# A change to a kernel

A Trainium2 kernel in raw Bass. Each change is traced through the code before it is run; then its result is given, and at the end why.

## The inputs

From the reference program:

~~~python
kernel_name = 'mk_seq_preln_d1_jaxref_r4_1ec1fd'
~~~

The reference program's inputs, by name, type and shape:

~~~text
L0_attn_u: float32 [2, 4096, 256]
L0_attn_W_in: float32 [4640, 256]
L0_attn_conv_w: float32 [4352, 4]
L0_attn_conv_b: float32 [4352]
L0_attn_z_bias: float32 [256]
L0_attn_D: float32 [32]
L0_attn_W_out: float32 [256, 256]
L0_ffn_weight: float32 [256, 256]
L0_ffn_bias: float32 [256]
L0_ffn_delta_w: float32 [256, 8]
L0_ffn_delta_act: float32 [1]
~~~

## The kernel

This version passes the check below. Parts that the changes do not touch are left out, as marked.

~~~python
from contextlib import ExitStack
import concourse.bass as bass
from concourse import mybir
ALU = mybir.AluOpType
ACT = mybir.ActivationFunctionType
F32, F16, BF16, I32 = mybir.dt.float32, mybir.dt.float16, mybir.dt.bfloat16, mybir.dt.int32
AX = mybir.AxisListType
P = 128
D = 256
KT = D // P
NH = 32
HD = D // NH
NS = 64
T = 512
Q = 64
NC = T // Q
NSUB = T // P
NP = NH // 2
HALO = 4
HT = T // 2
# ... lines 21 to 33 left out
W_X, W_Z = NP, NP + 1
# ... lines 35 to 37 left out
class Steps:
    def __init__(self, sem, names, lead=0):
        self.sem, self.names, self.lead = sem, names.split(), lead
    def after(self, name, turn):
        return (turn + self.lead) * len(self.names) + self.names.index(name) + 1
    def turns(self, n):
        return (n + self.lead) * len(self.names)
class Dmas:
    def __init__(self, sem):
        self.sem = sem
    def done(self, n):
        return n * 16 + 16
def build(nc, u, w_in, conv_w, conv_b, z_bias, d_skip, w_out, f_w, f_b, f_dw, f_da, constf, constb, out):
    NB, L, _ = u.shape
    BPB = L // T
    NBLK = NB * BPB
# ... lines 54 to 56 left out
    with ExitStack() as ctx:
        def sb(name, shape, dt=F32):
            return ctx.enter_context(nc.sbuf_tensor(name, shape, dt))
        def sem(name):
            return ctx.enter_context(nc.semaphore(name))
        cs_d = nc.dram_tensor("cs_d", [NBLK, NH, 3, T], BF16).ap()
        ecs_d = nc.dram_tensor("ecs_d", [NBLK, NH, T], F32).ap()
        yd_d = nc.dram_tensor("yd_d", [NBLK, D, T], F32).ap()
        yo_d = nc.dram_tensor("yo_d", [NBLK, NP, P, P], F32).ap()
        CF = sb("CF", [P, constf.shape[1]])
# ... lines 67 to 69 left out
        MK4 = sb("MK4", [P, NP, NSUB])
# ... lines 71 to 73 left out
        WALL = sb("WALL", [P, NP + 2, 2, KT, 2, P], F16)
        WA = sb("WA", [P, KT, 2, P], F16)
        PAR = sb("PAR", [P, NP + 1, 2, 5])
        UNDO = sb("UNDO", [P, 40])
        ZB = sb("ZB", [P, 2])
        DSK = sb("DSK", [P, 2])
        WOT = sb("WOT", [P, 2, D])
        WQT = sb("WQT", [P, KT, 3, D], BF16)
        FBP = sb("FBP", [3, D], BF16)
# ... lines 83 to 89 stand in the diff
        GZ = [sb(f"GZ{e}", [P, 2, T]) for e in range(2)]
        ZS = sb("ZS", [P, 2, T])
        XD = sb("XD", [P, NSUB, NH * 32])
        XW = sb("XW", [P, NSUB, NH * 32])
        WDT = [sb(f"WDT{e}", [P, NSUB, NH]) for e in range(2)]
        AB = sb("AB", [P, 10, P])
        CSP = sb("CSP", [P, 3, P], BF16)
        DM = sb("DM", [P, NP, NSUB, 2])
        D0 = sb("D0", [P, NP, 2 * HD, CS])
        SCR = sb("SCR", [P, NP, 2 * HD, CS])
        BTK = sb("BTK", [P, NSUB, P])
# ... lines 101 to 103 left out
        RS = [sb(f"RS{e}", [KD, NC, Q], BF16) for e in range(2)]
        RM = [sb(f"RM{e}", [KD, NC, 2 * Q], BF16) for e in range(2)]
        YDO = sb("YDO", [P, 4, 2, HT])
# ... lines 107 to 113 stand in the diff
        XQ = sb("XQ", [P, 2 * D], BF16)
        XQT = sb("XQT", [P, 2 * KT, P], BF16)
        POW = sb("POW", [P, NSUB])
# ... lines 117 to 120 left out
        UC = EU[:, 2 * T:4 * T].rearrange("p (s d) -> p s d", s=NSUB)
        XR = [XRB[:, 0, :], XRB[:, 1, :]]
        WRB = [YDO[:, :, :, :].rearrange("p a b t -> p (a b t)").rearrange("p (n d) -> p n d", d=D),
               EU[:, :].rearrange("p (n d) -> p n d", d=D)]
        CWR = sb("CWR", [P, NP + 1, 2, 5])
# ... lines 126 to 131 left out
        FB = GZ[1][0:1, 0, 0:D]
        FBS = sb("FBS", [1, 3, D], BF16)
# ... lines 134 to 152 left out
        w_dve = Steps(sem("w_dve"), "max floor expo scale undo par")
        w_act = Steps(sem("w_act"), "scaled")
        t_pe = Steps(sem("t_pe"), "t")
        t_act = Steps(sem("t_act"), "high", lead=2)
        t_dve = Steps(sem("t_dve"), "low", lead=2)
        o_dve = Steps(sem("o_dve"), "wout amax floor expo inv step inv2 xs clip bits clamp up q wq wq2 wq3 "
                                    "p1 r1 p2 r2 p3")
# ... lines 160 to 167 stand in the diff
        a_pool = Steps(sem("a_pool"), "xw0 xw gz", lead=1)
        h_pe = Steps(sem("h_pe"), "xt d0", lead=1)
        h_act = Steps(sem("h_act"), "xd d0", lead=1)
        h_pool = Steps(sem("h_pool"), "xw0 xw xs", lead=1)
        f_pe = Steps(sem("f_pe"), "b c", lead=3)
        f_act = Steps(sem("f_act"), "b3 b2 c3 c2", lead=3)
        f_dve = Steps(sem("f_dve"), "b0 b1 c0 c1", lead=3)
        f_pool = Steps(sem("f_pool"), "b c", lead=3)
        b_pe = Steps(sem("b_pe"), "t s n d", lead=2)
        b_act = Steps(sem("b_act"), "btk lm", lead=2)
        b_dve = Steps(sem("b_dve"), "carry scan", lead=2)
# ... lines 179 to 190 stand in the diff
        def at(i):
            return bass.ds(i, 1)
        def conv_turn(b, v, last):
# ... lines 194 to 198 left out
        def run_blocks(engine, body):
            body(0, 0, c=False, tail=False)
            body(1, 1, tail=False)
            if UNROLLED:
                for b in range(2, NBLK - 2):
                    body(b, b % 2)
            else:
                with engine.Fori(0, (NBLK - 4) // 2) as k:
                    for p in range(2):
                        body(k * 2 + 2 + p, p)
            body(NBLK - 2, 0, ln=False)
            body(NBLK - 1, 1, a=False, ln=False)
        @blk.sync
        def _(sync):
            for dmas in (*st_out, st_cs, *st_y):
                sync.sem_inc(dmas.sem, dmas.done(0))
            def load_u(b):
                sync.wait_ge(a_pe.sem, a_pe.after("ut1", b - 1))
                sync.dma_start(LNU[:, :, :], u_v[b]).then_inc(ld_u, 16)
            def load_weights(c):
                if c >= 2:
                    sync.wait_ge(t_pe.sem, t_pe.after("t", 3 if c == 2 else 4 * c - 6))
                dst = WRB[c % 2]
                if c == 0:
                    sync.dma_start(dst[:, 0:2, :], w_in[0:D].rearrange("(t p) d -> p t d", p=P)).then_inc(ld_w[0], 16)
                    sync.dma_start(dst[:, 2:4, :], w_in[CH_Z:CH_Z + D].rearrange("(t p) d -> p t d", p=P)
                                   ).then_inc(ld_w[0], 16)
                    for s in range(NSUB):
                        sync.dma_start(dst[s * NH:(s + 1) * NH, 4, :], w_in[CH_A:CH_A + NH]).then_inc(ld_w[0], 16)
# ... lines 228 to 265 left out
            def store_y(b, j, g):
                e = j % 2
                sync.wait_ge(y_act.sem, y_act.after("ysb", g))
# ... lines 269 to 272 left out
            def store_sums(b):
# ... lines 274 to 278 left out
                sync.dma_start(ecs_d[b].rearrange("h (s t) -> s h t", s=NSUB), AB[:, 6, :]).then_inc(st_cs.sem, 16)
            def load_c(b):
# ... lines 281 to 286 left out
                for half in range(2):
                    cols = slice(half * HT, (half + 1) * HT)
                    for ct in range(2):
                        pairs = yo_d[b].rearrange("j (s r) t -> s j r t", s=NSUB)[:, ct * (NP // 2):(ct + 1) * (NP // 2)]
                        for s in range(2):
                            sync.dma_start(YO[half][:, ct, s * P:(s + 1) * P],
                                           pairs[half * 2 + s, :, 0:16, :]).then_inc(ld_y, 16)
                    sync.dma_start(YD[half], yd_d[b].rearrange("(c p) t -> p c t", p=P)[:, :, cols]).then_inc(ld_y, 16)
                sync.wait_ge(c_dve.sem, c_dve.after("res1", b - 1))
                sync.dma_start(UC, u_v[b]).then_inc(ld_uc, 16)
            def store_c(b, half):
                sync.wait_ge(c_dve.sem, c_dve.after(f"out{half}", b))
                sync.dma_start(out_v[b][half], XR[half].rearrange("p (s d) -> p s d", s=2)).then_inc(st_out[half].sem, 16)
# ... lines 300 to 319 left out
            sync.dma_start(LNU[:, :, :], u_v[0]).then_inc(ld_u, 16)
# ... lines 321 to 361 left out
            for half in range(2):
                sync.wait_ge(st_out[half].sem, st_out[half].done(NBLK))
# ... lines 364 to 370 left out
        def _(dve):
# ... lines 372 to 377 left out
            for steps in (t_dve, a_dve, b_dve, m_dve, c_dve):
                dve.sem_inc(steps.sem, steps.turns(0))
# ... lines 380 to 382 left out
            def l_stats(b, tiles):
                for s in tiles:
                    i = v_.bn_stats(STA[:, s, :], LNU[:, s, :])
                if NSUB - 1 in tiles:
                    i.then_inc(l_dve.sem, 1)
            def l_begin(b):
                dve.wait_ge(ld_u, b * 16 + 16)
            def l_sums(b):
                dve.wait_ge(l_dve.sem, l_dve.after("stats", b))
                for s in range(NSUB):
                    i = v_.bn_aggr(MVA[:, s, :], STA[:, s, :])
# ... lines 394 to 405 stand in the diff
                    dve.wait_ge(w_dve.sem, w_dve.after(name, c))
                amax, rs = WS[:, 0, 0:n], WS[:, 1, 0:n]
# ... lines 408 to 414 left out
                v_.tensor_scalar(rs.bitcast(I32), amax.bitcast(I32), -1.0, float((254 + W_EXP) << 23),
                                 ALU.mult, ALU.add).then_inc(w_dve.sem, 1)
# ... lines 417 to 420 left out
                if c == 0:
                    src, dst, back = CWR[:, W_X], PAR[:, W_X], undo[:, 0:2]
                else:
                    pairs = slice(c * 4 - 4, c * 4)
                    src = CWR[:, pairs].rearrange("p n t k -> p (n t) k")
                    dst = PAR[:, pairs].rearrange("p n t k -> p (n t) k")
# ... lines 427 to 431 left out
            def w_low(i):
                bank = ps[2][:, i % 2, :]
                dve.wait_ge(t_act.sem, t_act.after("high", i))
                if i == 2:
                    v_.tensor_tensor(WA[:, :, 1, :], bank[:, 0:D].rearrange("p (k m) -> p k m", k=KT), WA[:, :, 0, :],
                                     ALU.subtract).then_inc(t_dve.sem, 1)
                else:
                    dst = WALL[:, (W_X, W_Z, None, *range(NP))[i]]
                    v_.tensor_tensor(dst[:, :, :, 1, :], bank.rearrange("p (t k m) -> p t k m", t=2, k=KT),
                                     dst[:, :, :, 0, :], ALU.subtract).then_inc(t_dve.sem, 1)
            def conv_first(tv, tile, pair, dst):
                name = "bc"[tile]
                src = (psB, psC)[tile]
# ... lines 445 to 449 left out
                v_.scalar_tensor_tensor(t, tap(src, 1), par[:, 1:2], t, ALU.mult, ALU.add).then_inc(f_dve.sem, 1)
            def scan(b, j, g):
                if j == 0:
                    dve.wait_ge(a_act.sem, a_act.after("d0", b))
                if j == NP // 2:
                    dve.wait_ge(h_act.sem, h_act.after("d0", b))
                dve.wait_ge(b_pe.sem, b_pe.after("n", g))
                v_.tensor_tensor_scan(SCR[:, j].rearrange("n a c -> n (a c)"), D0[:, j].rearrange("n a c -> n (a c)"),
                                      psN, 0.0, ALU.mult, ALU.add).then_inc(b_dve.sem, 1)
# ... lines 459 to 462 left out
            def masked(g):
                dve.wait_ge(b_pe.sem, b_pe.after("s", g))
                dve.wait_ge(b_act.sem, b_act.after("lm", g))
                v_.tensor_tensor(halves(MM[:, :]), psS, halves(LM[:, :]), ALU.mult).then_inc(m_dve.sem, 1)
            def a_low(b, p, i):
                dve.wait_ge(a_pe.sem, a_pe.after(f"ut{i}", b))
                dve.wait_ge(a_act.sem, a_act.after(f"uh{i}", b))
                cols = slice(HALO + i * HT, HALO + (i + 1) * HT)
                v_.scalar_tensor_tensor(UT[p][:, :, 1, cols], split(psG, HT), U_SCALE, UT[p][:, :, 0, cols],
                                        ALU.mult, ALU.subtract).then_inc(a_dve.sem, 1)
            def a_halo(b, p):
                v_.tensor_scalar(UT[p][:, :, :, 0:HALO], UT[1 - p][:, :, :, T:T + HALO], keep[:, at(b * NP)], None,
                                 ALU.mult).then_inc(a_dve.sem, 1)
# ... lines 476 to 480 left out
            def a_relu(b):
                dve.wait_ge(a_act.sem, a_act.after("abs", b))
                v_.tensor_scalar(AB[:, 0, :], psG[:, 0:P], UNDO[:, 4:5], 0.0, ALU.mult, ALU.max).then_inc(a_dve.sem, 1)
            def a_sums(b):
                then = a_then(b)
                dve.wait_ge(a_act.sem, a_act.after("ln", b))
# ... lines 487 to 500 left out
            def a_chunks(b):
# ... lines 502 to 504 left out
                v_.tensor_tensor(DM[:, :, :, :].rearrange("h j s c -> h (j s) c"), ends,
                                 MK4[:, :, :].rearrange("h j s -> h (j s)").unsqueeze(2).broadcast_to([P, NP * NSUB, 2]),
                                 ALU.mult).then_inc(a_dve.sem, 1)
            def c_then(b):
                def then(ins, name):
                    ins.then_inc(c_dve.sem, 1)
                    dve.wait_ge(c_dve.sem, c_dve.after(name, b))
                return then
            def c_res(b, i):
# ... lines 514 to 516 left out
                v_.tensor_tensor(XR[i], psG, UC[:, 2 * i:2 * i + 2, :].rearrange("p s d -> p (s d)"), ALU.add
                                 ).then_inc(c_dve.sem, 1)
            def c_stats(b, i):
                dve.wait_ge(c_dve.sem, c_dve.after(f"res{i}", b))
                for s in range(2):
                    k = v_.bn_stats(STC[:, i, s, :], XR[i][:, s * D:(s + 1) * D])
                k.then_inc(c_dve.sem, 1)
            def c_sums(b, i):
                dve.wait_ge(c_dve.sem, c_dve.after(f"stats{i}", b))
                for s in range(2):
                    k = v_.bn_aggr(MVC[:, i, s, :], STC[:, i, s, :])
                k.then_inc(c_dve.sem, 1)
                dve.wait_ge(c_dve.sem, c_dve.after(f"aggr{i}", b))
                v_.tensor_scalar(VEC[:, i, :], MVC[:, i, :, 1], EPS, None, ALU.add).then_inc(c_dve.sem, 1)
            q_e, q_inv, q_step = QE[:, 0, :], QE[:, 1, :], QE[:, 2, :]
            def exponents(then, x, src):
                then(v_.tensor_reduce(q_e, split(src), AX.X, ALU.max, apply_absolute_value=True), "amax" + x)
                then(v_.tensor_scalar(q_e, q_e, TINY, None, ALU.max), "floor" + x)
                then(v_.tensor_scalar(q_e.bitcast(I32), q_e.bitcast(I32), EXPONENT, None, ALU.bitwise_and), "expo" + x)
                then(v_.tensor_scalar(q_inv.bitcast(I32), q_e.bitcast(I32), -1.0, float(256 << 23), ALU.mult, ALU.add),
# ... lines 537 to 539 left out
            def clipped(then, x):
                then(v_.tensor_scalar(QX[:, :], QX[:, :], 6.0, -6.0, ALU.min, ALU.max), "clip" + x)
            def round_bits(then, x):
                then(v_.tensor_scalar(QM[:, :].bitcast(I32), QX[:, :].bitcast(I32), EXPONENT, None, ALU.bitwise_and),
                     "bits" + x)
            def round_clamp(then, x):
                then(v_.tensor_scalar(QM[:, :], QM[:, :], 1.0, 4.0, ALU.max, ALU.min), "clamp" + x)
            def round_up(then, x):
# ... lines 548 to 561 stand in the diff
                                                  q_inv.unsqueeze(2).broadcast_to([P, 2 * NQB, QB]),
                                                  ALU.mult, ALU.mult), f"xs{i}")
                clipped(c_then(b), str(i))
            def c_quantised(b, i):
                dve.wait_ge(c_dve.sem, c_dve.after(f"q{i}", b))
# ... lines 567 to 570 left out
                v_.tensor_tensor(split(XQ[:, :]), split(QX[:, :]),
                                 q_step.unsqueeze(2).broadcast_to([P, 2 * NQB, QB]), ALU.mult).then_inc(c_dve.sem, 1)
            def c_out(b, i):
                dve.wait_ge(c_pe.sem, c_pe.after(f"ffn{i}", b))
                v_.tensor_tensor(XR[i], psG, XR[i], ALU.add).then_inc(c_dve.sem, 1)
# ... lines 576 to 578 left out
            def o_scale():
                dve.wait_ge(o_pe.sem, o_pe.after("wout", 0))
                o_then(v_.tensor_copy(WOT[:, :, :], split(psG, D)), "wout")
# ... lines 582 to 615 left out
            def body(b, p, a=True, c=True, tail=True, ln=True):
                g0 = b * NP
                for v in range(SLOTS):
# ... lines 619 to 680 left out
                    if v == 6 and ln:
                        l_begin(b + 2)
                        l_stats(b + 2, (0, 1))
                    if v == 7 and ln:
# ... lines 685 to 702 stand in the diff
                        o_round()
                    if v == 16 and not c:
                        o_parts()
            l_begin(0)
# ... lines 707 to 714 stand in the diff
            a_low(0, 0, 0)
            a_low(0, 0, 1)
            v_.memset(UT[0][:, :, :, 0:HALO], 0.0).then_inc(a_dve.sem, 1)
# ... lines 718 to 729 left out
            l_begin(1)
            l_stats(1, range(NSUB))
            l_sums(1)
# ... lines 733 to 740 stand in the diff
            bias_parts()
            carry(0, 0)
            run_blocks(dve, body)
            scan(NBLK - 1, NP - 1, NG - 1)
            masked(NG - 1)
            c_scale(NBLK - 2, 1)
            round_bits(c_then(NBLK - 2), "1")
            round_clamp(c_then(NBLK - 2), "1")
            round_up(c_then(NBLK - 2), "1")
            round_down(c_then(NBLK - 2), "1")
            c_quantised(NBLK - 2, 1)
            c_out(NBLK - 2, 1)
            t = NBLK - 1
            c_res(t, 0)
# ... lines 755 to 761 stand in the diff
            round_clamp(c_then(t), "0")
            round_up(c_then(t), "0")
# ... lines 764 to 770 stand in the diff
            round_clamp(c_then(t), "1")
            round_up(c_then(t), "1")
# ... lines 773 to 776 left out
        def _(pool):
            g_ = nc.gpsimd
            g_.memset(XW[:], 0.0)
            g_.memset(POW[:], -0.5).then_inc(zeroed, 1)
            for steps in (a_pool, h_pool, c_pool):
                pool.sem_inc(steps.sem, steps.turns(0))
            pool.sem_inc(f_pool.sem, f_pool.turns(-1))
            pool.wait_ge(zeroed, 2)
            def add_taps(tv, tile, dst):
# ... lines 786 to 793 stand in the diff
                x = XD[rows, :, :].rearrange("p s (h w) -> p s h w", w=32)
                w = XW[rows, :, :].rearrange("p s (h w) -> p s h w", w=32)
                return g_.tensor_tensor(w[:, :, heads, half:16:2], x[:, :, heads, half * 16:half * 16 + HD],
                                        WDT[p][rows, :, heads].unsqueeze(3).broadcast_to([Q, NSUB, NH // 2, HD]),
                                        ALU.mult)
            def weigh_halves(steps, b, p, ct):
                weighted(ct, 0, p).then_inc(steps.sem, 1)
                pool.wait_ge(steps.sem, steps.after("xw0", b))
                weighted(ct, 1, p).then_inc(steps.sem, 1)
                pool.wait_ge(steps.sem, steps.after("xw", b))
# ... lines 804 to 808 left out
            def h_weighted(b, p):
                pool.wait_ge(b_pe.sem, b_pe.after("n", b * NP - 1))
                pool.wait_ge(h_act.sem, h_act.after("xd", b))
# ... lines 812 to 818 left out
            def a_gate(b, p, ct):
                if ct == 0:
                    pool.wait_ge(a_act.sem, a_act.after("sig", b))
                i = g_.tensor_tensor(GZ[p][:, ct, :], GZ[p][:, ct, :], ZS[:, ct, :], ALU.mult)
                if ct:
                    i.then_inc(a_pool.sem, 1)
            def c_step(b, name, p, i):
                cols = slice(i * HT, (i + 1) * HT)
                if name == "yo":
                    pool.wait_ge(ld_y, (b + 1) * (Y_DMAS * 16))
                    ins = g_.tensor_tensor(YO[i], YO[i], ECS[:, :, cols], ALU.mult)
                elif name == "yd":
                    pool.wait_ge(c_pool.sem, c_pool.after(f"yo{i}", b))
                    ins = g_.tensor_tensor(YO[i], YO[i], YD[i], ALU.add)
                elif name == "yx":
                    pool.wait_ge(h_pool.sem, h_pool.after("xs", b))
                    pool.wait_ge(c_pool.sem, c_pool.after(f"yd{i}", b))
                    ins = g_.tensor_tensor(YO[i], YO[i], XC[p][:, :, cols], ALU.add)
                else:
                    pool.wait_ge(a_pool.sem, a_pool.after("gz", b))
                    pool.wait_ge(c_pool.sem, c_pool.after(f"yx{i}", b))
                    ins = g_.tensor_tensor(YO[i], YO[i], GZ[p][:, :, cols], ALU.mult)
# ... lines 841 to 850 stand in the diff
                    tv = conv_turn(b, v, not a)
                    if front == "X":
# ... lines 853 to 865 left out
                    if v == 9 and ln:
# ... lines 867 to 905 left out
            for i in range(2):
                for name in ("yo", "yd", "yx", "gate"):
                    c_step(NBLK - 1, name, 1, i)
            for i in range(2):
                c_root(NBLK - 1, i)
        @blk.scalar
        def _(act):
            a_ = nc.scalar
            act.wait_ge(ld_const, N_CONST * 16)
            a_.activation(FS[:, 0, 0:2 * NQB], FDW[:, :, :].rearrange("p a b -> p (a b)"), ACT.Tanh, scale=4.0)
            a_.activation(FS[:, 0, 2 * NQB:], FDA[:, :], ACT.Tanh, scale=4.0).then_inc(o_act.sem, 1)
            act.wait_ge(o_act.sem, o_act.after("tanh", 0))
            a_.activation(FS[:, 2, :], FS[:, 0, :], ACT.Exp, scale=-0.5 * LN2).then_inc(o_act.sem, 1)
            a_.activation(FS[:, 1, :], FS[:, 0, :], ACT.Exp, scale=0.5 * LN2).then_inc(o_act.sem, 1)
            a_.preload_act_table_set("natural_log_exp_and_others")
            for steps in (t_act, a_act, h_act, b_act, y_act, c_act):
                act.sem_inc(steps.sem, steps.turns(0))
            act.sem_inc(f_act.sem, f_act.turns(-1))
            def w_scaled(c, n):
                act.wait_ge(w_dve.sem, w_dve.after("scale", c))
                for i in range(n):
                    k = a_.activation(WRB[c % 2][:, i, :], WRB[c % 2][:, i, :], ACT.Copy, scale=WS[:, 1, i:i + 1])
                k.then_inc(w_act.sem, 1)
            def w_high(i):
                bank = ps[2][:, i % 2, :]
                act.wait_ge(t_pe.sem, t_pe.after("t", i))
                if i == 2:
                    a_.activation(WA[:, :, 0, :], bank[:, 0:D].rearrange("p (k m) -> p k m", k=KT), ACT.Copy
                                  ).then_inc(t_act.sem, 1)
                else:
                    dst = WALL[:, (W_X, W_Z, None, *range(NP))[i]]
                    a_.activation(dst[:, :, :, 0, :].rearrange("p t k m -> p (t k) m"),
                                  bank.rearrange("p (t m) -> p t m", m=P), ACT.Copy).then_inc(t_act.sem, 1)
            def conv_last(tv, tile, pair, dst):
                name = "bc"[tile]
                src = (psB, psC)[tile]
                par = PAR[:, pair, tile, :]
                act.wait_ge(f_pe.sem, f_pe.after(name, tv))
                a_.activation(halves(dst), tap(src, 3), ACT.Identity, bias=par[:, 4:5], scale=par[:, 3:4]
                              ).then_inc(f_act.sem, 1)
            def conv_next(tv, tile, pair):
                name = "bc"[tile]
                src = (psB, psC)[tile]
                par = PAR[:, pair, tile, :]
                act.wait_ge(f_pool.sem, f_pool.after(name, tv - 1))
                a_.activation(halves(TAP[tile][:, :]), tap(src, 2), ACT.Copy, scale=par[:, 2:3]
                              ).then_inc(f_act.sem, 1)
            def b_tokens(g):
                act.wait_ge(b_pe.sem, b_pe.after("t", g))
                a_.activation(BTK[:, :, :].rearrange("p s c -> p (s c)"), psT, ACT.Copy).then_inc(b_act.sem, 1)
            def decays(g):
                act.wait_ge(b_pe.sem, b_pe.after("d", g))
                act.wait_ge(m_dve.sem, m_dve.after("m", g - 1))
                a_.activation(LM[:, :], psT, ACT.Exp).then_inc(b_act.sem, 1)
            def outputs(j, g, n):
                e = j % 2
# ... lines 962 to 967 stand in the diff
                              ).then_inc(a_act.sem, 1)
            def a_abs(b):
                act.wait_ge(a_pe.sem, a_pe.after("a", b))
                a_.activation(AB[:, 1, :], psG[:, 0:P], ACT.Abs, scale=UNDO[:, 4:5]).then_inc(a_act.sem, 1)
            def a_logs(b):
                act.wait_ge(a_act.sem, a_act.after("abs", b))
                a_.activation(AB[:, 2, :], AB[:, 1, :], ACT.Exp, scale=-1.0).then_inc(a_act.sem, 1)
                act.wait_ge(a_act.sem, a_act.after("e", b))
                a_.activation(AB[:, 3, :], AB[:, 2, :], ACT.Ln, bias=1.0).then_inc(a_act.sem, 1)
            def a_decays(b):
                act.wait_ge(a_dve.sem, a_dve.after("tail", b))
                a_.activation(AB[:, 8, :], AB[:, 7, :], ACT.Exp).then_inc(a_act.sem, 1)
                act.wait_ge(st_cs.sem, st_cs.done(b * CS_DMAS))
                a_.activation(AB[:, 6, :], AB[:, 5, :], ACT.Exp).then_inc(a_act.sem, 1)
            def a_weights(b, p):
# ... lines 983 to 985 left out
                a_.activation(WDT[p][:, :, :].rearrange("p s h -> p (s h)"), psG[:, 0:P], ACT.Copy
                              ).then_inc(a_act.sem, 1)
            def decay_rows(ct):
                jobs = slice(ct * (NP // 2), (ct + 1) * (NP // 2))
                src = psG[:, 0:NP // 2 * NC].rearrange("n (j a c) -> n j a c", a=1, c=NC)
# ... lines 991 to 1010 left out
            def h_tokens(b):
# ... lines 1012 to 1014 left out
                token_rows(1).then_inc(h_act.sem, 1)
            def h_rows(b):
                act.wait_ge(b_dve.sem, b_dve.after("scan", b * NP - 1))
                act.wait_ge(h_pe.sem, h_pe.after("d0", b))
                decay_rows(1).then_inc(h_act.sem, 1)
            def a_z(b, p, ct):
                if ct == 0:
                    act.wait_ge(c_pool.sem, c_pool.after("gate1", b - 2) if not isinstance(b, int) or b >= 2 else 1)
                act.wait_ge(a_pe.sem, a_pe.after(f"z{ct}", b))
                a_.activation(halves(GZ[p][:, ct, :]), (psB, psC)[ct][:, :, 0:HT], ACT.Identity, bias=ZB[:, ct:ct + 1],
                              scale=UNDO[:, 2 + ct:3 + ct]).then_inc(a_act.sem, 1)
            def a_exp(b, p):
                act.wait_ge(a_pool.sem, a_pool.after("gz", b - 1))
                act.wait_ge(a_act.sem, a_act.after("z1", b))
                a_.activation(ZS[:, :, :], GZ[p][:, :, :], ACT.Exp, scale=-1.0).then_inc(a_act.sem, 1)
            def a_sigmoid(b):
                act.wait_ge(a_act.sem, a_act.after("ez", b))
                a_.activation(ZS[:, :, :], ZS[:, :, :], ACT.Ln, bias=1.0).then_inc(a_act.sem, 1)
                act.wait_ge(a_act.sem, a_act.after("lz", b))
                a_.activation(ZS[:, :, :], ZS[:, :, :], ACT.Exp, scale=-1.0).then_inc(a_act.sem, 1)
            def c_tokens(b, i):
# ... lines 1036 to 1040 left out
                a_.activation(XQT[:, :, :].rearrange("p k t -> p (k t)"), psGb, ACT.Copy).then_inc(c_act.sem, 1)
            def body(b, p, a=True, c=True, tail=True, ln=True):
                g0 = b * NP
                for v in range(SLOTS):
# ... lines 1045 to 1052 left out
                    if front == "X":
                        if a:
                            if c:
                                act.wait_ge(c_pool.sem, c_pool.after("gate1", b - 1))
# ... lines 1057 to 1078 left out
                    if v == 4:
                        h_rows(b)
                    if v == 5 and a:
# ... lines 1082 to 1087 stand in the diff
                        a_tokens(b + 1)
                    if v == 15 and c:
                        c_tokens(b - 1, 0)
# ... lines 1091 to 1106 left out
                        a_logs(b + 1)
                    if v == 6 and a:
                        a_weights(b + 1, 1 - p)
# ... lines 1110 to 1115 stand in the diff
            a_high(0, 0, 1)
            w_scaled(1, 8)
            a_abs(0)
# ... lines 1119 to 1131 left out
            for i in range(7, 11):
                w_high(i)
            a_z(0, 0, 0)
# ... lines 1135 to 1140 stand in the diff
            w_scaled(4, 8)
            for i in range(15, 19):
                w_high(i)
            act.wait_ge(w_dve.sem, w_dve.after("par", 4))
            run_blocks(act, body)
            b_tokens(NG - 1)
            outputs(NP - 2, NG - 2, (NG // 2 - 1) * YST_DMAS)
# ... lines 1148 to 1153 stand in the diff
        def _(pe):
            mm = nc.tensor.matmul
            pe.wait_ge(ld_const, N_CONST * 16)
            pe.sem_inc(f_pe.sem, f_pe.turns(-1))
            for steps in (h_pe, b_pe, y_pe, c_pe):
                pe.sem_inc(steps.sem, steps.turns(0))
            def transpose(dst, src, idt=None):
                return nc.tensor.transpose(dst, src, (ident if idt is None else idt))
# ... lines 1162 to 1171 left out
            def products(dst, w, utp, cols, quadrant=False):
# ... lines 1173 to 1187 left out
            def tokens(tv, e, g):
                pe.wait_ge(f_pool.sem, f_pool.after("b", tv))
                pe.wait_ge(b_act.sem, b_act.after("lm", g - 1))
# ... lines 1191 to 1193 left out
            def states(b, j, g):
# ... lines 1195 to 1199 left out
                pe.wait_ge(b_act.sem, b_act.after("btk", g))
# ... lines 1201 to 1216 left out
            def scores(tv, e, g):
                pe.wait_ge(f_pool.sem, f_pool.after("c", tv))
                pe.wait_ge(y_act.sem, y_act.after("ysb", g - 1))
# ... lines 1220 to 1227 left out
            def outputs(b, j, g):
# ... lines 1229 to 1231 left out
                if j == NP // 2:
                    pe.wait_ge(h_act.sem, h_act.after("xd", b))
                pe.wait_ge(y_act.sem, y_act.after("ysb", g - 1))
                pe.wait_ge(m_dve.sem, m_dve.after("m", g))
                for half in range(2):
                    for sub in range(NSUB):
                        t = sub * P + half * Q
                        mm(psY[sub * 32:sub * 32 + 16, Q + half * Q:2 * Q + half * Q], SCR[:, j, :, 2 * sub + half],
                           BC[e][:, 1, t:t + Q], start=True, stop=True)
                for hh in range(2):
                    for sub in range(NSUB):
                        base = j * 64 + hh * 24
                        i = mm(psY[sub * 32:(sub + 1) * 32, 0:Q], XD[:, sub, base:base + 32],
# ... lines 1245 to 1251 stand in the diff
                                      LNU[:, i * 2 + s, k * P:(k + 1) * P])
                x.then_inc(a_pe.sem, 1)
            def a_project(b, p):
                pe.wait_ge(a_act.sem, a_act.after("uh1", b))
                pe.wait_ge(a_dve.sem, a_dve.after("ul1", b))
                for s in range(NSUB):
                    i = products(psG[s * NH:(s + 1) * NH, 0:P], WA[:, :, :, 0:NH], UT[p],
                                 slice(HALO + s * P, HALO + (s + 1) * P), quadrant=True)
# ... lines 1260 to 1263 left out
            def decay_ends(ct, steps):
                jobs = slice(ct * (NP // 2), (ct + 1) * (NP // 2))
                mm(psG[:, 0:NP // 2 * NC], SELH[:, :], DM[:, jobs, :, :].rearrange("h j s c -> h (j s c)"),
                   start=True, stop=True).then_inc(steps.sem, 1)
# ... lines 1268 to 1272 left out
            def x_transpose(p, ct, steps):
                for s in range(NSUB):
                    i = transpose(psG[:, s * P:(s + 1) * P], XC[p][:, ct, s * P:(s + 1) * P])
                i.then_inc(steps.sem, 1)
            def c_project(b, i):
                pe.wait_ge(c_pool.sem, c_pool.after(f"gate{i}", b))
# ... lines 1279 to 1283 left out
            def c_transpose(b, i):
                pe.wait_ge(c_dve.sem, c_dve.after(f"xq{i}", b))
# ... lines 1286 to 1288 left out
            def c_linear(b, i):
                pe.wait_ge(c_act.sem, c_act.after(f"xqt{i}", b))
                for s in range(2):
                    dst = psG[:, s * D:(s + 1) * D]
# ... lines 1293 to 1298 left out
            def body(b, p, a=True, c=True, tail=True, ln=True):
                g0 = b * NP
                def first(v):
                    if v == 0 and a:
                        if tail:
                            pe.wait_ge(c_dve.sem, c_dve.after("out0", b - 2))
# ... lines 1305 to 1315 left out
                    if v == 3:
# ... lines 1317 to 1319 left out
                        else:
                            pe.wait_ge(c_dve.sem, c_dve.after("out0", b - 2))
                        pe.wait_ge(f_pool.sem, f_pool.after("c", -1 if first_block(b) else conv_turn(b - 1, 10, False)))
                        x_transpose(p, 1, h_pe)
                    if v == 4:
                        pe.wait_ge(h_act.sem, h_act.after("xd", b))
                        h_rows(b)
                    if v == 9 and c:
                        if tail:
                            pe.wait_ge(c_dve.sem, c_dve.after("out1", b - 2))
# ... lines 1330 to 1333 left out
                    if v == 11 and c:
                        pe.wait_ge(c_dve.sem, c_dve.after("res0", b - 1))
                        c_project(b - 1, 1)
                    if v == 12 and a:
                        if c:
                            pe.wait_ge(c_dve.sem, c_dve.after("res1", b - 1))
# ... lines 1340 to 1346 left out
                    if v == 15 and c:
                        if a:
                            pe.wait_ge(a_act.sem, a_act.after("xd", b + 1))
                        else:
                            pe.wait_ge(c_dve.sem, c_dve.after("res1", b - 1))
# ... lines 1352 to 1363 left out
                def second(v):
                    if v == 5 and a:
                        pe.wait_ge(h_act.sem, h_act.after("d0", b))
                        a_weights(b + 1)
                    if v == 6 and tail:
                        if a:
                            pe.wait_ge(a_act.sem, a_act.after("wdt", b + 1))
                        else:
                            pe.wait_ge(h_act.sem, h_act.after("d0", b))
# ... lines 1373 to 1473 left out
            pe.wait_ge(c_dve.sem, c_dve.after("out0", last - 1))
# ... lines 1475 to 1477 left out
            pe.wait_ge(c_dve.sem, c_dve.after("out1", last - 1))
            c_project(last, 0)
            pe.wait_ge(c_dve.sem, c_dve.after("res0", last))
            c_project(last, 1)
            pe.wait_ge(c_dve.sem, c_dve.after("res1", last))
            c_transpose(last, 0)
            c_linear(last, 0)
            pe.wait_ge(c_dve.sem, c_dve.after("out0", last))
# ... lines 1486 to 1519 left out
        args.append(nc.dram_tensor(name, a.shape, mybir.dt.from_np(a.dtype), kind="ExternalInput").ap())
# ... lines 1521 to 1530 left out
~~~

## The check

Each version is built for the chip and then run in the instruction-level simulator with its race detector on. The run must end, and the outputs must be finite and agree with the reference within bounds. A version can fail by a data race, a semaphore race, a deadlock, NaN or inf, wrong values, a read of memory that it has not written, or a refusal by the build. The simulator fills memory that was never written with NaN and refuses most reads of bytes that still belong to an earlier tile.

## Change 1, to the kernel above

~~~diff
--- before.py
+++ after.py
@@ -83,7 +83,7 @@
         UT = [sb(f"UT{e}", [P, KT, 2, HALO + T], F16) for e in range(2)]
         LNU = sb("LNU", [P, NSUB, D])
         STA, MVA = sb("STA", [P, NSUB, 6]), sb("MVA", [P, NSUB, 2])
-        VEA, RSTDA = sb("VEA", [P, NSUB]), sb("RSTDA", [P, NSUB])
+        VEA, RSTDA, NBA = sb("VEA", [P, NSUB]), sb("RSTDA", [P, NSUB]), sb("NBA", [P, NSUB])
         BC = [sb(f"BC{e}", [P, 2, T]) for e in range(2)]
         TAP = [sb(f"TAP{i}", [P, T]) for i in range(2)]
         XC = [sb(f"XC{e}", [P, 2, T]) for e in range(2)]
@@ -107,7 +107,7 @@
         EU = sb("EU", [P, 4 * T])
         XRB = sb("XRB", [P, 2, 2 * D])
         STC, MVC = sb("STC", [P, 2, 2, 6]), sb("MVC", [P, 2, 2, 2])
-        VEC, RSTDC = sb("VEC", [P, 2, 2]), sb("RSTDC", [P, 2, 2])
+        VEC, RSTDC, NBC = sb("VEC", [P, 2, 2]), sb("RSTDC", [P, 2, 2]), sb("NBC", [P, 2, 2])
         QX = sb("QX", [P, 2 * D])
         QM = sb("QM", [P, 2 * D])
         QE = sb("QE", [P, 3, 2 * NQB])
@@ -160,8 +160,9 @@
         r_dve = Steps(sem("r_dve"), "b1 s1 b2 s2 b3")
         o_act = Steps(sem("o_act"), "tanh down up")
         o_pe = Steps(sem("o_pe"), "wout wq")
-        l_dve = Steps(sem("l_dve"), "stats aggr eps norm0 norm1")
-        l_pool = Steps(sem("l_pool"), "rstd")
+        l_dve = Steps(sem("l_dve"), "stats aggr eps")
+        l_act = Steps(sem("l_act"), "norm0 norm1")
+        l_pool = Steps(sem("l_pool"), "rstd shift")
         a_pe = Steps(sem("a_pe"), "ut0 ut1 a wdt d0 xt z0 z1")
         a_act = Steps(sem("a_act"), "uh0 uh1 abs e ln wd ecs wdt d0 xd z0 z1 ez lz sig", lead=1)
         a_dve = Steps(sem("a_dve"), "ul0 ul1 halo relu dt cs tail p1 r1 p2 r2 p3 dm", lead=1)
@@ -179,12 +180,13 @@
         m_dve = Steps(sem("m_dve"), "m", lead=2)
         y_pe = Steps(sem("y_pe"), "y", lead=2)
         y_act = Steps(sem("y_act"), "ysb", lead=2)
-        c_dve = Steps(sem("c_dve"), "res0 stats0 aggr0 eps0 res1 norm0 amax0 floor0 expo0 inv0 step0 xs0 clip0 stats1 "
-                                    "bits0 clamp0 up0 q0 xq0 aggr1 eps1 norm1 amax1 floor1 expo1 inv1 step1 "
+        c_dve = Steps(sem("c_dve"), "res0 stats0 aggr0 eps0 res1 amax0 floor0 expo0 inv0 step0 xs0 clip0 stats1 "
+                                    "bits0 clamp0 up0 q0 xq0 aggr1 eps1 amax1 floor1 expo1 inv1 step1 "
                                     "out0 xs1 clip1 bits1 clamp1 up1 q1 xq1 out1", lead=1)
         c_act = Steps(sem("c_act"), "xqt0 xqt1", lead=1)
+        n_act = Steps(sem("n_act"), "norm0 norm1", lead=1)
         c_pe = Steps(sem("c_pe"), "wot0 wot1 xqt0 ffn0 xqt1 ffn1", lead=1)
-        c_pool = Steps(sem("c_pool"), "yo0 yd0 yx0 gate0 yo1 yd1 yx1 gate1 rstd0 rstd1", lead=1)
+        c_pool = Steps(sem("c_pool"), "yo0 yd0 yx0 gate0 yo1 yd1 yx1 gate1 rstd0 shift0 rstd1 shift1", lead=1)
         blk = ctx.enter_context(nc.Block())
         N_CONST = 8 + 2 * NSUB + 3
         N_RC = 8
@@ -394,12 +396,6 @@
                 i.then_inc(l_dve.sem, 1)
                 dve.wait_ge(l_dve.sem, l_dve.after("aggr", b))
                 v_.tensor_scalar(VEA[:, :], MVA[:, :, 1], EPS, None, ALU.add).then_inc(l_dve.sem, 1)
-            def l_norm(b, half):
-                dve.wait_ge(l_pool.sem, l_pool.after("rstd", b))
-                for s in (half * 2, half * 2 + 1):
-                    i = v_.tensor_scalar(LNU[:, s, :], LNU[:, s, :], MVA[:, s, 0:1], RSTDA[:, s:s + 1],
-                                         ALU.subtract, ALU.mult)
-                i.then_inc(l_dve.sem, 1)
             def w_scales(c, n):
                 def then(ins, name):
                     ins.then_inc(w_dve.sem, 1)
@@ -548,14 +544,8 @@
                 then(v_.scalar_tensor_tensor(QX[:, :], QM[:, :], MAGIC, QX[:, :], ALU.mult, ALU.add), "up" + x)
             def round_down(then, x):
                 then(v_.scalar_tensor_tensor(QX[:, :], QM[:, :], -MAGIC, QX[:, :], ALU.mult, ALU.add), "q" + x)
-            def c_norm(b, i):
-                dve.wait_ge(c_pool.sem, c_pool.after(f"rstd{i}", b))
-                for s in range(2):
-                    cols = slice(s * D, (s + 1) * D)
-                    k = v_.tensor_scalar(QX[:, cols], XR[i][:, cols], MVC[:, i, s, 0:1], RSTDC[:, i, s:s + 1],
-                                         ALU.subtract, ALU.mult)
-                k.then_inc(c_dve.sem, 1)
-                dve.wait_ge(c_dve.sem, c_dve.after(f"norm{i}", b))
+            def c_exponents(b, i):
+                dve.wait_ge(n_act.sem, n_act.after(f"norm{i}", b))
                 exponents(c_then(b), str(i), QX[:, :])
             def c_scale(b, i):
                 c_then(b)(v_.scalar_tensor_tensor(split(QX[:, :]), split(QX[:, :]), FS[:, 2, 2 * NQB:2 * NQB + 1],
@@ -685,18 +675,14 @@
                         l_stats(b + 2, (2, 3))
                     if v == 8 and ln:
                         l_sums(b + 2)
-                    if v == 9 and ln:
-                        l_norm(b + 2, 0)
-                    if v == 10 and ln:
-                        l_norm(b + 2, 1)
                     if v == 12 and c:
-                        c_norm(b - 1, 0)
+                        c_exponents(b - 1, 0)
                     if v == 14 and c:
                         round_up(c_then(b - 1), "0")
                         round_down(c_then(b - 1), "0")
                         c_quantised(b - 1, 0)
                     if v == 16 and c:
-                        c_norm(b - 1, 1)
+                        c_exponents(b - 1, 1)
                     if v == 7 and not c:
                         o_scale()
                     if v == 11 and not c:
@@ -707,8 +693,6 @@
             l_stats(0, range(NSUB))
             l_sums(0)
             w_scales(0, 5)
-            l_norm(0, 0)
-            l_norm(0, 1)
             w_low(0)
             w_low(1)
             w_low(2)
@@ -733,8 +717,6 @@
             w_scales(3, 8)
             for i in range(11, 15):
                 w_low(i)
-            l_norm(1, 0)
-            l_norm(1, 1)
             w_scales(4, 8)
             for i in range(15, 19):
                 w_low(i)
@@ -755,7 +737,7 @@
             c_stats(t, 0)
             c_sums(t, 0)
             c_res(t, 1)
-            c_norm(t, 0)
+            c_exponents(t, 0)
             c_scale(t, 0)
             c_stats(t, 1)
             round_bits(c_then(t), "0")
@@ -764,7 +746,7 @@
             round_down(c_then(t), "0")
             c_quantised(t, 0)
             c_sums(t, 1)
-            c_norm(t, 1)
+            c_exponents(t, 1)
             c_out(t, 0)
             c_scale(t, 1)
             round_bits(c_then(t), "1")
@@ -786,8 +768,11 @@
                 name = "bc"[tile]
                 pool.wait_ge(f_dve.sem, f_dve.after(name + "1", tv))
                 g_.tensor_tensor(dst, dst, TAP[tile][:, :], ALU.add).then_inc(f_pool.sem, 1)
-            def root(dst, src, steps):
-                g_.tensor_tensor(dst, src, POW[:, 0:src.shape[1]], ALU.pow).then_inc(steps.sem, 1)
+            def root(dst, shift, mean, var, steps, name, turn):
+                g_.tensor_scalar(shift, mean, -1.0, None, ALU.mult)
+                g_.tensor_tensor(dst, var, POW[:, 0:var.shape[1]], ALU.pow).then_inc(steps.sem, 1)
+                pool.wait_ge(steps.sem, steps.after(name, turn))
+                g_.tensor_tensor(shift, shift, dst, ALU.mult).then_inc(steps.sem, 1)
             def weighted(ct, half, p):
                 rows = slice(half * Q, (half + 1) * Q)
                 heads = slice(ct * (NH // 2), (ct + 1) * (NH // 2))
@@ -841,10 +826,10 @@
                 ins.then_inc(c_pool.sem, 1)
             def c_root(b, i):
                 pool.wait_ge(c_dve.sem, c_dve.after(f"eps{i}", b))
-                root(RSTDC[:, i, :], VEC[:, i, :], c_pool)
+                root(RSTDC[:, i, :], NBC[:, i, :], MVC[:, i, :, 0], VEC[:, i, :], c_pool, f"rstd{i}", b)
             def l_root(b):
                 pool.wait_ge(l_dve.sem, l_dve.after("eps", b))
-                root(RSTDA[:, :], VEA[:, :], l_pool)
+                root(RSTDA[:, :], NBA[:, :], MVA[:, :, 0], VEA[:, :], l_pool, "rstd", b)
             def body(b, p, a=True, c=True, tail=True, ln=True):
                 for v in range(SLOTS):
                     front = FRONT[v]
@@ -962,6 +947,23 @@
                 act.wait_ge(st_y[e].sem, st_y[e].done(n))
                 act.wait_ge(y_pe.sem, y_pe.after("y", g))
                 a_.activation(YSB[e][:, :], psY, ACT.Copy).then_inc(y_act.sem, 1)
+            def l_norm(b, half):
+                act.wait_ge(l_pool.sem, l_pool.after("shift", b))
+                for s in (half * 2, half * 2 + 1):
+                    i = a_.activation(LNU[:, s, :], LNU[:, s, :], ACT.Identity, bias=NBA[:, s:s + 1],
+                                      scale=RSTDA[:, s:s + 1])
+                i.then_inc(l_act.sem, 1)
+            def c_norm(b, i):
+                if i:
+                    act.wait_ge(c_dve.sem, c_dve.after("xq0", b))
+                else:
+                    act.wait_ge(c_dve.sem, c_dve.after("xq1", b - 1))
+                act.wait_ge(c_pool.sem, c_pool.after(f"shift{i}", b))
+                for s in range(2):
+                    cols = slice(s * D, (s + 1) * D)
+                    k = a_.activation(QX[:, cols], XR[i][:, cols], ACT.Identity, bias=NBC[:, i, s:s + 1],
+                                      scale=RSTDC[:, i, s:s + 1])
+                k.then_inc(n_act.sem, 1)
             def a_high(b, p, i):
                 act.wait_ge(a_pe.sem, a_pe.after(f"ut{i}", b))
                 a_.activation(UT[p][:, :, 0, HALO + i * HT:HALO + (i + 1) * HT], split(psG, HT), ACT.Copy, scale=U_SCALE
@@ -1082,6 +1084,14 @@
                         a_decays(b + 1)
                     if v == 7 and tail:
                         c_tokens(b - 2, 1)
+                    if v == 10 and ln:
+                        l_norm(b + 2, 0)
+                    if v == 11 and ln:
+                        l_norm(b + 2, 1)
+                    if v == 12 and c:
+                        c_norm(b - 1, 0)
+                    if v == 16 and c:
+                        c_norm(b - 1, 1)
                     if v == 12 and a:
                         a_rows(b + 1)
                     if v == 13 and a:
@@ -1110,6 +1120,8 @@
                     if v == 15 and a:
                         a_sigmoid(b + 1)
             w_scaled(0, 5)
+            l_norm(0, 0)
+            l_norm(0, 1)
             for i in range(3):
                 w_high(i)
             a_high(0, 0, 0)
@@ -1135,6 +1147,8 @@
             a_z(0, 0, 1)
             a_exp(0, 0)
             a_sigmoid(0)
+            l_norm(1, 0)
+            l_norm(1, 1)
             w_scaled(3, 8)
             for i in range(11, 15):
                 w_high(i)
@@ -1148,6 +1162,8 @@
             decays(NG - 1)
             outputs(NP - 1, NG - 1, (NG // 2 - 1) * YST_DMAS)
             c_tokens(NBLK - 2, 1)
+            c_norm(NBLK - 1, 0)
+            c_norm(NBLK - 1, 1)
             c_tokens(NBLK - 1, 0)
             c_tokens(NBLK - 1, 1)
         @blk.tensor
@@ -1245,7 +1261,7 @@
                                MM[:, (hh * NSUB + sub) * Q:(hh * NSUB + sub + 1) * Q], start=hh == 0, stop=hh == 1)
                 i.then_inc(y_pe.sem, 1)
             def u_transpose(b, i):
-                pe.wait_ge(l_dve.sem, l_dve.after("norm1" if i else "norm0", b))
+                pe.wait_ge(l_act.sem, l_act.after(f"norm{i}", b))
                 for s in range(2):
                     for k in range(KT):
                         x = transpose(psG[:, k * HT + s * P:k * HT + (s + 1) * P],
~~~

### Trace

1. The hunks in order.
- Hunks 1 and 2: new buffers `NBA` [P, 4] and `NBC` [P, 2, 2] in F32, 16 bytes per partition each.
- Hunk 3: `l_dve` drops to "stats aggr eps". New `l_act` "norm0 norm1" has no lead. `l_pool` becomes "rstd shift".
- Hunk 4: `c_dve` loses norm0 and norm1. New `n_act = Steps(sem("n_act"), "norm0 norm1", lead=1)`. `c_pool` gains shift0 and shift1.
- Hunks 5 to 11: on the vector queue `l_norm` goes and `c_norm` becomes `c_exponents`, which waits on `n_act`. The calls follow in body, prologue and tail.
- Hunks 12 and 13: on the pool queue `root` also computes -mean * rstd into `NBA` or `NBC`.
- Hunks 14 to 18: on the scalar queue `l_norm` and `c_norm` are defined and called at slots 10, 11, 12 and 16, in the prologue and in the tail.
- Hunk 19: `u_transpose` waits on `l_act`.

2. Counts of `c_dve` after the change. The names are res0 1, stats0 2, aggr0 3, eps0 4, res1 5, amax0 6 to step0 10, xs0 11, clip0 12, stats1 13, bits0 14, clamp0 15, up0 16, q0 17, xq0 18, aggr1 19, eps1 20, amax1 21 to step1 25, out0 26, xs1 27, clip1 28, bits1 29, clamp1 30, up1 31, q1 32, xq1 33, out1 34. One turn is 34. The tail for t issues res0, stats0, sums (aggr0, eps0), res1, amax0 onward, xs0, clip0, stats1, bits0 through xq0, aggr1, eps1, amax1 onward, out0, xs1. That agrees with the list, and the removed norm increments match the removed names.

3. `l_act` and `l_pool`. `l_act` has lead 0, so after("norm0", 0) is 1 and after("norm1", 0) is 2. `l_norm(0, 0)` and `l_norm(0, 1)` raise it to 1 and 2. `u_transpose(0, 0)` waits for 1, `u_transpose(0, 1)` for 2, and for b=1 the waits are 3 and 4. `l_pool` gives rstd 1 and shift 2 for b=0; `root` waits for 1, then increments to 2, and the scalar queue waits for 2. These counts agree without any initial increment.

4. Is the shift read in `root` safe? `g_.tensor_scalar(shift, mean, ...)` has no increment. The pow after it carries one, and `pool.wait_ge(steps.sem, steps.after(name, turn))` stands before the multiply. The Trainium skill's GPSIMD page says core k keeps its own 16 partitions and warns about partitions that a different core wrote. All three instructions cover the same partitions, so each core reads its own bytes, and the PSUM page states that this queue is strict FIFO. Operands are SBUF, so the pool engine's lack of PSUM access is not touched.

5. Can the pool overwrite `NBA` for block b+2 while the scalar engine reads it for b+1? `l_root(b + 2)` waits for eps of b+2. That follows `l_begin(b + 2)`, which waits on `ld_u`. `load_u` waits for `a_pe.after("ut1", b - 1)` with its b equal to b+2, that is ut1 of b+1. The transpose waited for `l_act` norm1 of b+1. The chain closes, and it covers `MVA`, `RSTDA` and `LNU` as well.

6. `l_norm` operands: `LNU[:, s, :]` in place, Identity, with `[P, 1]` scale and bias. It computes x * rstd - mean * rstd, the same normalisation. ScalarE accepts per-partition scale and bias. `NBA` is written by `root` before "shift" is counted. Nothing is wrong in the operands.

7. `c_norm` and `QX`. For i=0 it waits for xq1 of the previous block, the last read of `QX` there. For b=0 that is (-1+1)*34+33 = 33, and the vector queue starts `c_dve` with `dve.sem_inc(steps.sem, steps.turns(0))`, which is 34. So it passes. For i=1 it waits for xq0 of the same block, 34+18 = 52 for b=0. `XR[i]` is overwritten by `c_out` only after the vector queue has waited for the norm.

8. `n_act`, by number. `Steps.after` returns (turn + lead) * 2 + index + 1. With lead 1, after("norm0", 0) is 3 and after("norm1", 0) is 4. For the first real increment to mean norm0 of block 0, the semaphore has to stand at turns(0) = 2 beforehand. Who adds this 2? The constructor only stores fields: `self.sem, self.names, self.lead = sem, names.split(), lead`. The scalar queue's loop reads `for steps in (t_act, a_act, h_act, b_act, y_act, c_act):`, without `n_act`, and the diff does not alter it. The next line handles `f_act` only. The loops of the other queues are `(t_dve, a_dve, b_dve, m_dve, c_dve)`, `(a_pool, h_pool, c_pool)` and `(h_pe, b_pe, y_pe, c_pe)`. The name `n_act` is new in this diff, so an unchanged left-out line cannot use it. Its only uses are the definition, the wait in `c_exponents` and `k.then_inc(n_act.sem, 1)`. The semaphore therefore starts at 0.

9. The first trips. `run_blocks` does body(0, 0, c=False), where `c_norm` is not called. In body(1, 1) at slot 12, the scalar queue runs `c_norm(0, 0)`: it waits for 33, then for shift0, and raises `n_act` from 0 to 1. The vector queue runs `c_exponents(0, 0)` at slot 12 and waits for `n_act` >= 3. The value is 1, so it stays there.

10. Can later increments release it? The next increment comes from `c_norm(0, 1)` at slot 16, which first waits for `c_dve` >= 52. The vector queue has issued at most res0, stats0, aggr0, eps0 and res1 of block 0, so `c_dve` is at most 34+5 = 39. Increments 40 to 52 stand behind the blocked wait on the same queue. So `n_act` never exceeds 1 and the 3 is never met. Other queues then stop too: the tensor queue needs xq0 for `c_transpose`, and the scalar queue stops at slot 16 at the latest. This holds on every schedule.

11. The remaining places, briefly. `c_pool` has 12 names, and c_root gives rstd and shift per half in listed order; its lead is initialised through `(a_pool, h_pool, c_pool)`. `NBC` of block b is written after eps0 or eps1 of b; the vector queue reaches those only after its waits for the norms of b-1, whose scalar instructions read `NBC`. In the tail, `c_norm(t, 1)` precedes `c_tokens(t, 0)` on the scalar queue and needs xq0 and shift1. The vector queue provides both before its `c_out(t, 0)`, so no cycle arises there. The growth per partition is small.

12. Weighing. Steps 3 to 7 and 11 give no race, no unwritten read and no illegal operand. Step 8 leaves `n_act` two short, and step 10 shows that no increment makes up for it. The forecast is a hang in body(1, 1), with the vector queue waiting for 3 on a semaphore at 1 and the scalar queue waiting for `c_dve` at 52.

Verdict before the run: it deadlocks (chance of passing: 2 in 100).

### Result

The version deadlocked.

~~~text
DeadlockException: Deadlock detected!
simulate(): machine quiescent with 39 timeline(s) still parked — deadlock:
  core 0 I-10469: parked on SemWait { wait: SyncWait { sync_type: semaphore, id: 129, ant_name: Some("a_pe"), wait_mode: sem_ge_imm, wait_value: Some(23), wait_reg: None }, receive_overhead_ns: 8 }
  core 0 I-18709: parked on SemWait { wait: SyncWait { sync_type: semaphore, id: 138, ant_name: Some("f_dve"), wait_mode: sem_ge_imm, wait_value: Some(134), wait_reg: None }, receive_overhead_ns: 29 }
  core 0 I-2858: parked on SemWait { wait: SyncWait { sync_type: semaphore, id: 148, ant_name: Some("n_act"), wait_mo
~~~

## Trying a fix

Steps 8 to 10 found this fault. The printed `n_act` wait, cut before its value, fits the vector wait for 3 with the semaphore at 1. The waits `a_pe` 23 (z0 of block 2) and `f_dve` 134 also belong to `body(1, 1)`. The repair tried here supplies the missing `turns(0)` of 2.

~~~diff
--- before.py
+++ after.py
@@ -904,5 +904,5 @@
             a_.activation(FS[:, 1, :], FS[:, 0, :], ACT.Exp, scale=0.5 * LN2).then_inc(o_act.sem, 1)
             a_.preload_act_table_set("natural_log_exp_and_others")
-            for steps in (t_act, a_act, h_act, b_act, y_act, c_act):
+            for steps in (t_act, a_act, h_act, b_act, y_act, c_act, n_act):
                 act.sem_inc(steps.sem, steps.turns(0))
             act.sem_inc(f_act.sem, f_act.turns(-1))
~~~

With `n_act` in the scalar queue's loop the semaphore starts at 2, so norm0 of block 0 raises it to 3 and norm1 to 4, as `c_exponents` expects. All its increments stand on one queue, in order. The remaining risk is a cycle that the first hang hid: the scalar queue now blocks at slots 10, 12 and 16 on pool steps whose places are left out. The printed order of the steps makes that unlikely. Chance of passing: 86 in 100.

The patched version passed the check.

The run confirms that the missing start value was the only fault the check meets; the patched version was not run on a chip. The patch cures the fault, keeps the whole change and gives up nothing. Every other printed `Steps` counter with a lead gets its start value in a printed line, except `f_dve`, whose line must be among those left out. That the `f_dve` wait for 134 belongs to `body(1, 1)` is a guess: it is b1 of turn 30, but the body of `conv_turn` is left out.

## Why change 1 failed

The deciding rule is the code's own wait arithmetic: `after` counts the lead, so a counter with `lead=1` must first be raised by `turns(0)`.

Before the change, `c_norm` ran on the vector queue and counted in `c_dve`, whose start value the `dve.sem_inc` loop supplied. A chip would hang too (not run): the Trainium skill's page on debugging hangs lists unsatisfiable semaphore waits as a cause.

The trace in hindsight. The forecast of the trace was right, by the real cause. Step 8 decided it, and steps 9 and 10 carried it through.

Step 11 is false in "The vector queue provides both": it provides xq0 and eps1, while shift1 comes from `c_root` on the pool queue. The absence of a cycle still holds, since eps1 precedes `c_out(t, 0)`, and the patched version ran to its end.

Step 12 is likely false in "the scalar queue waiting for `c_dve` at 52". The z0 wait in the message is that of `a_z`, which stands before `a_sigmoid` at slot 15 and so likely before slot 16. The bound in step 10 survives.

The pass of the patched version settles steps 3 to 7 for the simulator only.

To carry over. When a change adds a `Steps` counter with a nonzero lead, find the `sem_inc` by `turns` that gives it its start value, and compute the first wait by number. A counter split off another does not inherit that start value.
